# Ranking of routed token–expert pairs: expert-major `chosen`, a masked scan into `upto`, two-matmul `rank`, and pair totals read from the rank bank

A Trainium2 kernel in raw Bass, reviewed for correctness before it was run.

## The reference

~~~python
import numpy as np
import jax
import jax.numpy as jnp
def _softmax(x, axis=-1):
    return jax.nn.softmax(x, axis=axis)
def _gelu(x):
    return jax.nn.gelu(x, approximate=True)
def _silu(x):
    return jax.nn.silu(x)
def _sigmoid(x):
    return jax.nn.sigmoid(x)
def _layernorm(x, axis=-1, eps=1e-05):
    m = jnp.mean(x, axis=axis, keepdims=True)
    v = jnp.var(x, axis=axis, keepdims=True)
    return (x - m) / jnp.sqrt(v + eps)
def _scatter_add(tgt, idx, src, axis=0):
    return tgt.at[idx].add(src)
def _segment_sum(src, seg, n):
    return jax.ops.segment_sum(src, seg, n)
kernel_name = 'mk_cond_seq_d2_seqx_r8_09370b'
def setup_inputs(seed: int=0):
    np.random.seed(seed)
    _w = jnp.asarray
    def _rec_inputs():
        import jax
        import jax.numpy as jnp
        _rk = jax.random.key(seed)
        x = -0.0002928 + 1 * jax.random.normal(jax.random.fold_in(_rk, 1), (64, 32, 128), jnp.float32)
        _lenS = 32 - jax.random.randint(jax.random.fold_in(_rk, 7), (64,), 0, max(1, 32 // 4) + 1, jnp.int32)
        _lenS2 = 32 - jax.random.randint(jax.random.fold_in(_rk, 8), (64,), 0, max(1, 32 // 4) + 1, jnp.int32)
        itok_B_0_7 = jax.random.randint(jax.random.fold_in(_rk, 11), (64,), 0, 8, jnp.int32)
        itok_B_6_14 = jax.random.randint(jax.random.fold_in(_rk, 12), (64,), 6, 15, jnp.int32)
        return (x, itok_B_0_7, itok_B_6_14)
    x, itok_B_0_7, itok_B_6_14 = _rec_inputs()
    def _L0_cond_setup():
        import jax, jax.numpy as jnp
        import numpy as np
        E, H, I = (8, 128, 512)
        B, S = (4, 128)
        LN_EPS = 1e-12
        key = jax.random.key(seed)
        ks = jax.random.split(key, 8)
        x = jax.random.normal(ks[0], (B, S, H), dtype=jnp.float32)
        expert_idx = jax.random.randint(ks[1], (B,), 0, E, dtype=jnp.int64)
        Wi = jax.random.normal(ks[2], (E, H, I), dtype=jnp.float32) * 0.02
        bi = jnp.zeros((E, I), dtype=jnp.float32)
        Wo = jax.random.normal(ks[3], (E, I, H), dtype=jnp.float32) * 0.02
        bo = jnp.zeros((E, H), dtype=jnp.float32)
        gamma = jnp.ones((E, H), dtype=jnp.float32)
        beta = jnp.zeros((E, H), dtype=jnp.float32)
        return {'input_tensor': x, 'expert_idx': expert_idx, 'Wi': Wi, 'bi': bi, 'Wo': Wo, 'bo': bo, 'gamma': gamma, 'beta': beta}
    _L0_cond_all = _L0_cond_setup()
    _L0_cond_in = {k: v for k, v in _L0_cond_all.items() if k in ('Wi', 'bi', 'Wo', 'bo', 'gamma', 'beta')}
    del _L0_cond_all
    def _L1_cond_setup():
        import jax, jax.numpy as jnp
        import numpy as np
        D = 128
        E = 8
        FF = 512
        TOPK = 2
        S = 32
        SE = 64
        SH = 128
        B, T = (2, 256)
        def _forward(x, subject_ids, ln_g, ln_b, subj_emb, hyp_w1, hyp_b1, hyp_w2, hyp_b2, sty_w1, sty_b1, sty_w2, sty_b2, router_w, exp_w1, exp_b1, exp_w2, exp_b2):
            mu = x.mean(-1, keepdims=True)
            var = x.var(-1, keepdims=True)
            h = (x - mu) * jax.lax.rsqrt(var + 1e-05) * ln_g + ln_b
            m_t = h.mean(1, keepdims=True)
            v_t = h.var(1, keepdims=True)
            h_norm = (h - m_t) * jax.lax.rsqrt(v_t + 1e-08)
            se = subj_emb[subject_ids]
            hyp = jax.nn.relu(se @ hyp_w1 + hyp_b1) @ hyp_w2 + hyp_b2
            sty = jax.nn.relu(hyp @ sty_w1 + sty_b1) @ sty_w2 + sty_b2
            gamma, beta = jnp.split(sty, 2, axis=-1)
            gamma = jax.nn.softplus(gamma) + 1e-08
            h = h_norm * gamma[:, None, :] + beta[:, None, :]
            h_flat = h.reshape(-1, D)
            probs = jax.nn.softmax(h_flat @ router_w, axis=-1)
            gates, idx = jax.lax.top_k(probs, TOPK)
            gates = gates / gates.sum(-1, keepdims=True)
            N = h_flat.shape[0]
            combine = jnp.zeros((N, E), h_flat.dtype).at[jnp.arange(N)[:, None], idx].add(gates)
            hid = jax.nn.relu(jnp.einsum('nd,edf->nef', h_flat, exp_w1) + exp_b1)
            eout = jnp.einsum('nef,efd->ned', hid, exp_w2) + exp_b2
            y = jnp.einsum('ned,ne->nd', eout, combine)
            return x + y.reshape(x.shape)
        key = jax.random.key(seed)
        ks = jax.random.split(key, 16)
        n = lambda k, sh, s=0.02: jax.random.normal(k, sh, dtype=jnp.float32) * s
        return {'x': jax.random.normal(ks[0], (B, T, D), dtype=jnp.float32), 'subject_ids': jax.random.randint(ks[1], (B,), 0, S), 'ln_g': jnp.ones((D,), jnp.float32), 'ln_b': jnp.zeros((D,), jnp.float32), 'subj_emb': n(ks[2], (S, SE)), 'hyp_w1': n(ks[3], (SE, SH), 1.0 / np.sqrt(SE)), 'hyp_b1': jnp.zeros((SH,), jnp.float32), 'hyp_w2': n(ks[4], (SH, SH), 1.0 / np.sqrt(SH)), 'hyp_b2': jnp.zeros((SH,), jnp.float32), 'sty_w1': n(ks[5], (SH, SH // 2), 1.0 / np.sqrt(SH)), 'sty_b1': jnp.zeros((SH // 2,), jnp.float32), 'sty_w2': n(ks[6], (SH // 2, 2 * D), 1.0 / np.sqrt(SH // 2)), 'sty_b2': jnp.zeros((2 * D,), jnp.float32), 'router_w': n(ks[7], (D, E), 1.0 / np.sqrt(D)), 'exp_w1': n(ks[8], (E, D, FF), 1.0 / np.sqrt(D)), 'exp_b1': jnp.zeros((E, FF), jnp.float32), 'exp_w2': n(ks[9], (E, FF, D), 1.0 / np.sqrt(FF)), 'exp_b2': jnp.zeros((E, D), jnp.float32)}
    _L1_cond_all = _L1_cond_setup()
    _L1_cond_in = {k: v for k, v in _L1_cond_all.items() if k in ('ln_g', 'ln_b', 'subj_emb', 'hyp_w1', 'hyp_b1', 'hyp_w2', 'hyp_b2', 'sty_w1', 'sty_b1', 'sty_w2', 'sty_b2', 'router_w', 'exp_w1', 'exp_b1', 'exp_w2', 'exp_b2')}
    del _L1_cond_all
    return {'x': x, 'itok_B_0_7': itok_B_0_7, 'itok_B_6_14': itok_B_6_14, 'L0_cond_Wi': _L0_cond_in['Wi'], 'L0_cond_bi': _L0_cond_in['bi'], 'L0_cond_Wo': _L0_cond_in['Wo'], 'L0_cond_bo': _L0_cond_in['bo'], 'L0_cond_gamma': _L0_cond_in['gamma'], 'L0_cond_beta': _L0_cond_in['beta'], 'L1_cond_ln_g': _L1_cond_in['ln_g'], 'L1_cond_ln_b': _L1_cond_in['ln_b'], 'L1_cond_subj_emb': _L1_cond_in['subj_emb'], 'L1_cond_hyp_w1': _L1_cond_in['hyp_w1'], 'L1_cond_hyp_b1': _L1_cond_in['hyp_b1'], 'L1_cond_hyp_w2': _L1_cond_in['hyp_w2'], 'L1_cond_hyp_b2': _L1_cond_in['hyp_b2'], 'L1_cond_sty_w1': _L1_cond_in['sty_w1'], 'L1_cond_sty_b1': _L1_cond_in['sty_b1'], 'L1_cond_sty_w2': _L1_cond_in['sty_w2'], 'L1_cond_sty_b2': _L1_cond_in['sty_b2'], 'L1_cond_router_w': _L1_cond_in['router_w'], 'L1_cond_exp_w1': _L1_cond_in['exp_w1'], 'L1_cond_exp_b1': _L1_cond_in['exp_b1'], 'L1_cond_exp_w2': _L1_cond_in['exp_w2'], 'L1_cond_exp_b2': _L1_cond_in['exp_b2']}
def reference(x, itok_B_0_7, itok_B_6_14, L0_cond_Wi, L0_cond_bi, L0_cond_Wo, L0_cond_bo, L0_cond_gamma, L0_cond_beta, L1_cond_ln_g, L1_cond_ln_b, L1_cond_subj_emb, L1_cond_hyp_w1, L1_cond_hyp_b1, L1_cond_hyp_w2, L1_cond_hyp_b2, L1_cond_sty_w1, L1_cond_sty_b1, L1_cond_sty_w2, L1_cond_sty_b2, L1_cond_router_w, L1_cond_exp_w1, L1_cond_exp_b1, L1_cond_exp_w2, L1_cond_exp_b2):
    import jax
    import jax.numpy as jnp
    def _L0_cond_ref(input_tensor, expert_idx, Wi, bi, Wo, bo, gamma, beta):
        import jax, jax.numpy as jnp
        import numpy as np
        E, H, I = (8, 128, 512)
        B, S = (4, 128)
        LN_EPS = 1e-12
        Wi_b = Wi[expert_idx]
        bi_b = bi[expert_idx]
        Wo_b = Wo[expert_idx]
        bo_b = bo[expert_idx]
        g_b = gamma[expert_idx]
        be_b = beta[expert_idx]
        h = jax.nn.gelu(jnp.einsum('bsh,bhi->bsi', input_tensor, Wi_b) + bi_b[:, None, :], approximate=False)
        o = jnp.einsum('bsi,bih->bsh', h, Wo_b) + bo_b[:, None, :]
        r = o + input_tensor
        mu = jnp.mean(r, axis=-1, keepdims=True)
        var = jnp.mean(jnp.square(r - mu), axis=-1, keepdims=True)
        y = (r - mu) * jax.lax.rsqrt(var + LN_EPS)
        return y * g_b[:, None, :] + be_b[:, None, :]
    def _L1_cond_ref(x, subject_ids, ln_g, ln_b, subj_emb, hyp_w1, hyp_b1, hyp_w2, hyp_b2, sty_w1, sty_b1, sty_w2, sty_b2, router_w, exp_w1, exp_b1, exp_w2, exp_b2):
        import jax, jax.numpy as jnp
        import numpy as np
        D = 128
        E = 8
        FF = 512
        TOPK = 2
        S = 32
        SE = 64
        SH = 128
        B, T = (2, 256)
        def _forward(x, subject_ids, ln_g, ln_b, subj_emb, hyp_w1, hyp_b1, hyp_w2, hyp_b2, sty_w1, sty_b1, sty_w2, sty_b2, router_w, exp_w1, exp_b1, exp_w2, exp_b2):
            mu = x.mean(-1, keepdims=True)
            var = x.var(-1, keepdims=True)
            h = (x - mu) * jax.lax.rsqrt(var + 1e-05) * ln_g + ln_b
            m_t = h.mean(1, keepdims=True)
            v_t = h.var(1, keepdims=True)
            h_norm = (h - m_t) * jax.lax.rsqrt(v_t + 1e-08)
            se = subj_emb[subject_ids]
            hyp = jax.nn.relu(se @ hyp_w1 + hyp_b1) @ hyp_w2 + hyp_b2
            sty = jax.nn.relu(hyp @ sty_w1 + sty_b1) @ sty_w2 + sty_b2
            gamma, beta = jnp.split(sty, 2, axis=-1)
            gamma = jax.nn.softplus(gamma) + 1e-08
            h = h_norm * gamma[:, None, :] + beta[:, None, :]
            h_flat = h.reshape(-1, D)
            probs = jax.nn.softmax(h_flat @ router_w, axis=-1)
            gates, idx = jax.lax.top_k(probs, TOPK)
            gates = gates / gates.sum(-1, keepdims=True)
            N = h_flat.shape[0]
            combine = jnp.zeros((N, E), h_flat.dtype).at[jnp.arange(N)[:, None], idx].add(gates)
            hid = jax.nn.relu(jnp.einsum('nd,edf->nef', h_flat, exp_w1) + exp_b1)
            eout = jnp.einsum('nef,efd->ned', hid, exp_w2) + exp_b2
            y = jnp.einsum('ned,ne->nd', eout, combine)
            return x + y.reshape(x.shape)
        return _forward(x, subject_ids, ln_g, ln_b, subj_emb, hyp_w1, hyp_b1, hyp_w2, hyp_b2, sty_w1, sty_b1, sty_w2, sty_b2, router_w, exp_w1, exp_b1, exp_w2, exp_b2)
    x = _L0_cond_ref(x, itok_B_0_7, L0_cond_Wi, L0_cond_bi, L0_cond_Wo, L0_cond_bo, L0_cond_gamma, L0_cond_beta)
    x = _L1_cond_ref(x, itok_B_6_14, L1_cond_ln_g, L1_cond_ln_b, L1_cond_subj_emb, L1_cond_hyp_w1, L1_cond_hyp_b1, L1_cond_hyp_w2, L1_cond_hyp_b2, L1_cond_sty_w1, L1_cond_sty_b1, L1_cond_sty_w2, L1_cond_sty_b2, L1_cond_router_w, L1_cond_exp_w1, L1_cond_exp_b1, L1_cond_exp_w2, L1_cond_exp_b2)
    return x
_drawn_inputs = setup_inputs
def setup_inputs(seed=0):
    import zlib
    import numpy as np
    out = dict(_drawn_inputs(seed))
    spreads = {'L0_cond_bi': (0.0, 0.1),
     'L0_cond_bo': (0.0, 0.1),
     'L0_cond_gamma': (1.0, 0.2),
     'L0_cond_beta': (0.0, 0.1),
     'L1_cond_ln_g': (1.0, 0.2),
     'L1_cond_ln_b': (0.0, 0.1),
     'L1_cond_hyp_b1': (0.0, 0.1),
     'L1_cond_hyp_b2': (0.0, 0.1),
     'L1_cond_sty_b1': (0.0, 0.1),
     'L1_cond_sty_b2': (0.0, 0.1),
     'L1_cond_exp_b1': (0.0, 0.1),
     'L1_cond_exp_b2': (0.0, 0.1)}
    factors = {}
    for name, (base, spread) in spreads.items():
        noise = np.random.default_rng([zlib.crc32(name.encode()), seed]).standard_normal(out[name].shape)
        drawn = base * np.exp(spread * noise) if base else spread * noise
        out[name] = jnp.asarray(drawn.astype(out[name].dtype))
    for name, factor in factors.items():
        out[name] = (out[name] * factor).astype(out[name].dtype)
    return out
~~~

## The kernel before

This version passed the check below.

Parts that the change does not touch are left out, as marked.

~~~python
from contextlib import ExitStack
import concourse.bass as bass
from concourse import mybir
F32 = mybir.dt.float32
I32 = mybir.dt.int32
U32 = mybir.dt.uint32
ALU = mybir.AluOpType
ACT = mybir.ActivationFunctionType
AX = mybir.AxisListType
P = 128
class Chain:
    def __init__(self, engine, semaphore):
        self.engine, self.semaphore, self.count = engine, semaphore, 0
    def mark(self, instruction):
        self.count += 1
        instruction.then_inc(self.semaphore, 1)
    def link(self, instruction):
        self.mark(instruction)
        self.join()
    def join(self):
        self.engine.wait_ge(self.semaphore, self.count)
def build(nc, x, expert_of, subject_of, Wi, bi, Wo, bo, gamma, beta, ln_g, ln_b, subj_emb, hyp_w1, hyp_b1,
          hyp_w2, hyp_b2, sty_w1, sty_b1, sty_w2, sty_b2, router_w, exp_w1, exp_b1, exp_w2, exp_b2, out):
    NS, S, D = x.shape
    E, _, FF = Wi.shape
    NU, SE = subj_emb.shape
    SH, SH2 = sty_w1.shape
    N = NS * S
    FT = FF // P
    TT = N // P
    SPT = P // S
    TILES = (2, 4, 4, 4, 2)
    NB, TB = len(TILES), max(TILES)
    TILE_AT = [sum(TILES[:b]) for b in range(NB + 1)]
    C, SB = TB * P, TB * SPT
    assert TILE_AT[NB] * P == N
    K = 2
    assert D == P
    G = SPT
    NW = (NS - E) // G + E
    NW2 = (K * N - E) // P + E
    assert NW % 2 == 0 and G * S == P
    NPAIR = NW // 2
    NP = NW * P
    NWP = -(-NW // 8) * 8
    SURE = (NS - (G - 1) * E) // G
    MOVE = 32
    assert NW - SURE == 12 and NS - (G - 1) * E == SURE * G
    FIRST_BOTH = 9
    def turned_bank(w):
        return 5 if w >= FIRST_BOTH and w % 2 else 2
    RS = 2 * N
    ROW = D + 2
    TRASH = 1 + K * N
    whole2 = lambda blocks: -(-(K * TILE_AT[blocks] * P - E * (P - 1)) // P)
    FIRST = 2
    PHASE_AT = [0] + [whole2(b) for b in range(FIRST, NB)] + [NW2]
    PHASES = [end - begin for begin, end in zip(PHASE_AT, PHASE_AT[1:])]
    LAST = len(PHASES) - 1
    assert PHASES == [5, 8, 8, 18]
    pair_rows = nc.dram_tensor("pair_rows", [E * RS, ROW], F32, kind="Internal").ap()
    y_rows = nc.dram_tensor("y_rows", [NW * P, D], F32, kind="Internal").ap()
    o_rows = nc.dram_tensor("o_rows", [TRASH + (NW2 + E) * P, D], F32, kind="Internal").ap()
    TPP = N // P
# ... lines 65 to 76 left out
    with ExitStack() as ctx:
        def sb(name, shape, dt=F32):
            return ctx.enter_context(nc.sbuf_tensor(name, shape, dt))
        def sem(name):
            return ctx.enter_context(nc.semaphore(name))
        bank = [ctx.enter_context(nc.psum_tensor(f"bank{i}", [P, 512], F32)) for i in range(8)]
# ... lines 83 to 108 left out
        FULL_S, FULL_W, REST_S, REST_W = range(4)
# ... lines 110 to 163 left out
        RING = 8
# ... lines 165 to 176 left out
        COUNT, MEAN, SQUARES = range(3)
        st1 = sb("st1", [P, 3, 2, 3])
        st2 = sb("st2", [P, 3, 2, 3])
        rstd1 = sb("rstd1", [P, 3, 2])
        rstd2 = sb("rstd2", [P, 3, 2])
        centred = sb("centred", [P, C])
        squared = sb("squared", [P, C])
        root = sb("root", [P, SB])
        hf = sb("hf", [P, C])
        top = sb("top", [P, TB, 8])
        top_at = sb("top_at", [P, TB, 8], U32)
        lead = sb("lead", [P, TB])
        gate = sb("gate", [P, TB])
        hot = sb("hot", [P, TB, K, E])
        chosen = sb("chosen", [P, 2, 1 + TB, E])
        slot_part = sb("slot_part", [P, TB, K, E])
        slot_f = sb("slot_f", [P, TB, K])
        slot = sb("slot", [P, TT * K], I32)
        rows = sb("rows", [P, TT, K, ROW])
        counts = sb("counts", [P, 2, E])
        quota = sb("quota", [P, E])
        taken = sb("taken", [P, E])
        taken_round = sb("taken_round", [P, E])
        windows2 = sb("windows2", [P, E])
        reached = sb("reached", [P, E])
        last2 = sb("last2", [P, E])
        left2 = sb("left2", [P, E])
# ... lines 204 to 218 left out
        moved = sb("moved", [P, NW2])
        dest = sb("dest", [P, NW2], I32)
        OUTS = 12
        weighted = sb("weighted", [P, OUTS, D])
        y_all = sb("y_all", [P, TPP * D])
        names = """ids emb_landed layer0_landed bias0_landed layer1_landed layer2_landed style_end_landed subject_id biases params_late wo gains style_bias w2 bias2
            betas consts consts2 consts3 masks pool_own dve_own act_own dve_const
            groups_ready groups_mm place_ready place_mm perm_ready windows_ready words_mm words_ready
            subject_ready slots_ready emb_mm emb_out style_mm style_out small_out sub_mm sub_out xt_mm xt_act xt_dve
            film_mm film_ready idx_mm idx_read bias_mm y_index_ready x_w_ready b1_out rows_numbered
            up_done gelu_done down_done var1 root1 r_read y_ready var2 root2 z_ready z_turned affine
            y_stored time_squared time_var time_root film_done routed tile3_copied rows_copied gates_done
            lead_ready chosen_ready carried filler_ready rank_mm slots_done counts_mm counts_read filled
            win2_ready expert_known win2_mm win2_out
            pairs_turned h_t_ready relu_done down2_done weighted_ready y_all_landed summed out_stored"""
        s = {name: sem(name) for name in names.split()}
        x_landed = [sem(f"x_landed{i}") for i in range(2)]
        ring_landed = [sem(f"ring_landed{i}") for i in range(RING)]
        scattered = [sem(f"scattered{i}") for i in range(NB)]
        pairs_landed = [sem(f"pairs_landed{i}") for i in range(8)]
        o_stored = [sem(f"o_stored{i}") for i in range(OUTS)]
        o_landed = [sem(f"o_landed{i}") for i in range(4)]
        block = ctx.enter_context(nc.Block())
        ROUND = 12582912.0
        ROUND4 = 4 * ROUND
# ... lines 244 to 247 left out
        def expert_at(engine, words, w, step):
            return engine.snap(words[w // 8] // E ** (w % 8) % E * step, min_val=0, max_val=(E - 1) * step)
        def tokens_at(engine, words, w):
            if w < SURE:
                return slice(w * P, (w + 1) * P)
            i, k = divmod(w - SURE, 4)
            start = engine.snap(words[i] // MOVE ** k % MOVE * S + (w * G - MOVE + 1) * S, min_val=0, max_val=w * P)
            return bass.ds(start, P)
        X_PARTS = ((0, 4), (4, 4), (8, 4), (12, 2), (14, 2))
        def sorted_part(i, n):
            at = bank[min(i, 3)][:, 0:n * P] if i < 4 else bank[4][:, 2 * P:4 * P]
            return at.rearrange("p (j n h) -> p j n h", j=n, h=2)
        def phase_of(w):
            return next(h for h in range(LAST + 1) if w < PHASE_AT[h + 1])
        def load_word2(engine, words, w):
            h = phase_of(w)
            i, k = divmod(w - PHASE_AT[h], 8)
            if k == 0:
                words[h, i] = engine.value_load(expert_words[0:1, h, i:i + 1], min_val=0, max_val=E ** 8 - 1)
        def expert2_at(engine, words, w, step):
            h = phase_of(w)
            i, k = divmod(w - PHASE_AT[h], 8)
            return engine.snap(words[h, i] // E ** k % E * step, min_val=0, max_val=(E - 1) * step)
        def ring_use(q):
            return ring_landed[q % RING], 16 * (q // RING + 1)
        @block.sync
        def _(sp):
            sp.dma_start(ids[:], expert_of.partition_broadcast(E)).then_inc(s["ids"], 16)
            sp.dma_start(hw1[:], hyp_w1).then_inc(s["layer0_landed"], 16)
            x_steps = x.rearrange("n (t h) d -> n h t d", h=2)
            for i in range(2):
                for h in range(2):
                    sp.dma_start(x_s[h::2, i * 8:(i + 1) * 8, :], x_steps[:, h, i * 8:(i + 1) * 8, :]).then_inc(x_landed[i], 16)
            def load_wo(e):
                sp.dma_start(wo_sb[:, e * FF:(e + 1) * FF].rearrange("p (t d) -> p t d", t=FT),
                             Wo[e].rearrange("(t p) d -> p t d", p=P)).then_inc(s["wo"], 16)
# ... lines 284 to 311 left out
            def store_filler():
                sp.wait_ge(s["filler_ready"], 1)
                sp.dma_start(pair_rows.rearrange("(e r) c -> r e c", e=E)[0:P], filler[:]).then_inc(s["filled"], 16)
            first_row = {}
            def load_window(w):
# ... lines 317 to 320 left out
            def load_pairs(w):
                if w in PHASE_AT:
                    for b in range(FIRST) if w == 0 else (PHASE_AT.index(w) + FIRST - 1,):
                        sp.wait_ge(scattered[b], 16 * TILES[b] * K)
                if w >= 8:
                    sp.wait_ge(s["weighted_ready"], w - 7)
# ... lines 327 to 432 left out
        def _(pool):
            own = Chain(pool, s["pool_own"])
            G_ = nc.gpsimd
            def count(dst, pattern, base=0, step=0):
                return G_.iota(dst, pattern=pattern, base=base, channel_multiplier=step,
                               allow_small_or_imprecise_dtypes=True)
            count(iota_diag[:], [[1, P]], step=-1).then_inc(s["consts"], 1)
            count(iota_part[:], [[1, 1]], step=1).then_inc(s["consts"], 1)
            G_.memset(ones[:], 1.0).then_inc(s["consts"], 1)
            count(iota_row[:], [[1, P]]).then_inc(s["consts"], 1)
            G_.memset(half_col[:], 0.5).then_inc(s["consts"], 1)
            pool.dma_start(sw1[:], sty_w1).then_inc(s["layer2_landed"], 16)
            pool.dma_start(cols[0:SH2, SB1:SB1 + 1], col(sty_b1)).then_inc(s["layer2_landed"], 16)
# ... lines 446 to 449 left out
            for k in range(8):
                G_.memset(win_weight[:, 0:NWP].rearrange("p (a b) -> p a b", b=8)[:, :, k], float(E ** k))\
                    .then_inc(s["consts2"], 1)
            for k in range(4):
                G_.memset(win_weight[:, NWP:].rearrange("p (a b) -> p a b", b=4)[:, :, k], float(MOVE ** k))\
                    .then_inc(s["consts2"], 1)
            G_.memset(word_offset[:, 0:3], 0.0).then_inc(s["consts2"], 1)
            G_.memset(word_offset[:, 3:6], float(MOVE ** 4 - 1)).then_inc(s["consts2"], 1)
            pool.dma_start(subject_ids[:], col(subject_of).unsqueeze(1).to_broadcast([NS, 2, 1])).then_inc(s["subject_id"], 16)
            for dst, src in ((b1_r[:], exp_b1), (rw_ident[:, 0:E], router_w), (cols[:, LG:LG + 1], col(ln_g)),
                             (cols[:, LB:LB + 1], col(ln_b))):
                pool.dma_start(dst, src).then_inc(s["params_late"], 16)
            pool.wait_ge(s["perm_ready"], 1)
            G_.memset(x_t[:, N:NP], 0.0).then_inc(s["consts3"], 1)
            own.link(G_.memset(part_of_quarter[:], 0.0))
            own.link(G_.memset(sample_mean[:], 0.0))
            for q in range(SPT):
                part = slice(q * S, (q + 1) * S)
                own.link(count(part_of_quarter[:, q, part], [[0, S]], step=S // 2))
                own.link(count(part_in_sample[part, :], [[1, 1]], step=1))
                own.link(G_.memset(sample_mean[part, part], 1.0 / S))
            G_.memset(minus_half[:], -0.5).then_inc(s["consts3"], 1)
            count(iota_expert[:], [[1, E]]).then_inc(s["masks"], 1)
            count(taken[:], [[RS // P, E]]).then_inc(s["masks"], 1)
            G_.memset(passed[:, 0:1], 1.0).then_inc(s["masks"], 1)
            G_.memset(passed[:, E:E + 1], 0.0).then_inc(s["masks"], 1)
            count(expert_base[:], [[RS, E]]).then_inc(s["masks"], 1)
            count(trash[:], [[P, NW2]], base=TRASH, step=1).then_inc(s["masks"], 1)
            count(part128[:], [[1, 1]], step=P).then_inc(s["masks"], 1)
            for k in range(8):
                G_.memset(pack_weight[:, :, k], float(E ** k)).then_inc(s["masks"], 1)
            own.link(G_.memset(chosen[:, 0, 0, :], 0.0))
            count(chosen[0:1, 0, 0, :], [[RS, E]]).then_inc(s["masks"], 1)
            own.link(G_.memset(filler[:], 0.0))
            count(filler[:, :, D], [[P, E]], base=TRASH + NW2 * P, step=1).then_inc(s["filler_ready"], 1)
            def root1(p):
                pool.wait_ge(s["var1"], p + 1)
                v = rstd1[:, p % 3, :]
                G_.tensor_tensor(v, v, minus_half[:, 0:2], ALU.pow).then_inc(s["root1"], 1)
            def root2(p):
                pool.wait_ge(s["var2"], p + 1)
                v = rstd2[:, p % 3, :]
                G_.tensor_tensor(v, v, minus_half[:, 0:2], ALU.pow).then_inc(s["root2"], 1)
            def root_time(b):
                pool.wait_ge(s["time_var"], b + 1)
                G_.tensor_tensor(root[:, 0:TILES[b] * SPT], root[:, 0:TILES[b] * SPT], minus_half[:, 0:TILES[b] * SPT], ALU.pow).then_inc(s["time_root"], 1)
            def scatter(b, first, last):
                for i in range(first, last):
                    if i == 0:
                        pool.wait_ge(s["rows_numbered"], 2)
                        pool.wait_ge(s["filled"], 16)
                        pool.wait_ge(s["slots_done"], b + 1)
                        pool.wait_ge(s["rows_copied"], b + 1)
                        pool.wait_ge(s["tile3_copied"], b + 1)
                        pool.wait_ge(s["gates_done"], 2 * (b + 1))
                    t, k = divmod(i, K)
                    at = TILE_AT[b] * K + i
                    pool.indirect_dma_start(pair_rows, bass.IndirectOffsetOnAxis(slot[:, at:at + 1], 0),
                                            rows[:, TILE_AT[b] + t, k, :], None).then_inc(scattered[b], 16)
            def store_out(w):
# ... lines 510 to 572 left out
        def _(dve):
            own = Chain(dve, s["dve_own"])
            V = nc.vector
# ... lines 576 to 581 left out
            own.mark(V.tensor_scalar(rw_ident[:, E:], iota_diag[:], 0.0, None, ALU.is_equal))
            V.tensor_scalar(tri[:], iota_diag[:], 0.0, None, ALU.is_gt).then_inc(s["dve_const"], 1)
            dve.wait_ge(s["consts"], 2)
            own.link(V.tensor_scalar(odd_part[:, 0:1], iota_part[:], 0.5, -0.25, ALU.mult, ALU.add))
# ... lines 586 to 607 left out
            V.scalar_tensor_tensor(place_of[:], place_part[:].unsqueeze(2).to_broadcast([E, NS, 2]), 2.0,
                                   of_expert[:].unsqueeze(2).to_broadcast([E, NS, 2]), ALU.mult, ALU.mult).then_inc(s["place_ready"], 1)
            own.link(V.tensor_tensor(full_end[:], before[FULL_W], each_of[:, FULL_W:FULL_W + 1], ALU.add))
            own.mark(V.tensor_scalar(win_before[:], iota8, full_end[:, 0:1], None, ALU.is_lt))
# ... lines 612 to 646 left out
            V.tensor_tensor(slot_of[:], gap_rest[:].unsqueeze(2).to_broadcast([E, NS, 2]),
                            of_expert[:].unsqueeze(2).to_broadcast([E, NS, 2]), ALU.mult).then_inc(s["slots_ready"], 1)
            sort_x(2, 8, 4)
            load_start(dve, starts, 1)
# ... lines 651 to 664 left out
                    V.tensor_scalar(x_w[:, w, :], x_t[:, tokens_at(dve, starts, w)], bo_c[:, w:w + 1], None, ALU.add)\
                        .then_inc(s["x_w_ready"], 1)
            def film_tables():
                dve.wait_ge(s["style_out"], 6)
                own.link(V.scalar_tensor_tensor(soft[:, 0, :], sty[:, 0:D], 0.0, soft[:, 1, :], ALU.max, ALU.add))
                V.tensor_scalar(sty[:, 0:D], soft[:, 0, :], 1e-8, None, ALU.add).then_inc(s["film_ready"], 1)
            def late_constants():
                dve.wait_ge(s["consts3"], 2)
                V.tensor_tensor(cmat[:], ident[:], sample_mean[:], ALU.subtract).then_inc(s["dve_const"], 1)
                dve.wait_ge(s["params_late"], 4 * 16)
                V.tensor_scalar(cols[:, LBN:LBN + 1], cols[:, LB:LB + 1], -1.0 / S ** 0.5, None, ALU.mult)\
                    .then_inc(s["dve_const"], 1)
                dve.wait_ge(s["masks"], 16)
                own.link(V.tensor_tensor(pack_mat[:], ident[:, 0:40].rearrange("p (a b) -> p a b", b=8), pack_weight[:],
                                         ALU.mult))
                V.tensor_reduce(pack_col[:], pack_mat[:], AX.X, ALU.add).then_inc(s["dve_const"], 1)
                own.link(V.tensor_scalar(taken_round[:], taken[:], ROUND, None, ALU.add))
            def number_rows():
                dve.wait_ge(s["idx_mm"], 1)
                own.mark(V.tensor_scalar(row_number[:], bank[7][:, 128:128 + TT], part_in_sample[:, 0:1], None, ALU.add))
                V.scalar_tensor_tensor(y_index[:], bank[7][:, 160:161], 2.0, odd_part[:, 0:1], ALU.mult, ALU.add)\
                    .then_inc(s["y_index_ready"], 1)
                V.tensor_copy(b1_c[:], bank[7][:, 192:192 + FT * E].rearrange("p (f e) -> p e f", f=FT))\
                    .then_inc(s["b1_out"], 1)
                own.join()
                V.tensor_scalar(rows[:, :, 0, D], row_number[:], float(K), 1.0, ALU.mult, ALU.add).then_inc(s["rows_numbered"], 1)
                V.tensor_scalar(rows[:, :, 1, D], row_number[:], float(K), 2.0, ALU.mult, ALU.add).then_inc(s["rows_numbered"], 1)
            def moments(p, both, st, var, eps):
                own.link(V.bn_stats(st[:, p % 3].rearrange("p h c -> p (h c)"), both.rearrange("p (h d) -> p d h", h=2)))
                return V.tensor_scalar(var[:, p % 3, :], st[:, p % 3, :, SQUARES], 1.0 / D, eps, ALU.mult, ALU.add)
            def residual(p, h):
                return bank[3 + p % 2][:, h * D:(h + 1) * D]
            def moments1(p):
                dve.wait_ge(s["down_done"], 2 * p + 2)
                moments(p, bank[3 + p % 2][:, 0:2 * D], st1, rstd1, 1e-12).then_inc(s["var1"], 1)
            def gain_of(i, w):
                return (gamma_all, beta_all)[i][:, bass.ds(expert_at(dve, experts, w, D), D)]
            def shift(p):
                if p == 0:
# ... lines 704 to 726 left out
            def var_time(b):
                n = TILES[b] * SPT
                dve.wait_ge(s["time_squared"], b + 1)
                own.link(V.tensor_reduce(root[:, 0:n], samples(squared[:, 0:n * S]), AX.X, ALU.add))
                V.tensor_scalar(root[:, 0:n], root[:, 0:n], 1e-8, None, ALU.add).then_inc(s["time_var"], 1)
            def film(b):
                n, at = TILES[b] * SPT, TILE_AT[b] * SPT
                dve.wait_ge(s["time_root"], b + 1)
                if b == 0:
                    dve.wait_ge(s["small_out"], 3)
                own.link(V.tensor_tensor(root[:, 0:n], root[:, 0:n], film_a[:, at:at + n], ALU.mult))
                own.link(V.scalar_tensor_tensor(samples(centred[:, 0:n * S]), samples(h0_t[:, at * S:(at + n) * S]),
                                                cols[:, LB:LB + 1], each(root[:, 0:n], n), ALU.subtract, ALU.mult))
                if b:
                    dve.wait_ge(s["routed"], b)
                V.tensor_tensor(samples(hf[:, 0:n * S]), samples(centred[:, 0:n * S]), each(film_b[:, at:at + n], n), ALU.add)\
                    .then_inc(s["film_done"], 1)
            def choose(b):
                n = TILES[b]
                logits = lambda t: bank[6][:, t * (E + D):t * (E + D) + E] if t < n - 1 else bank[7][:, 0:E]
                dve.wait_ge(s["routed"], b + 1)
                for t in range(n):
                    own.mark(V.max(top[:, t, :], logits(t)))
                own.join()
                for t in range(n):
                    own.mark(V.max_index(top_at[:, t, :], top[:, t, :], logits(t)))
                if b:
                    dve.wait_ge(s["gates_done"], 2 * b)
                V.tensor_tensor(lead[:, 0:n], top[:, 0:n, 0], top[:, 0:n, 1], ALU.subtract).then_inc(s["lead_ready"], 1)
                own.join()
                own.link(V.tensor_tensor(hot[:, 0:n], iota_expert[:].unsqueeze(1).unsqueeze(1).to_broadcast([P, n, K, E]),
                                         top_at[:, 0:n, 0:K].unsqueeze(3).to_broadcast([P, n, K, E]), ALU.is_equal))
                V.tensor_tensor(chosen[:, b % 2, 1:1 + n, :], hot[:, 0:n, 0, :], hot[:, 0:n, 1, :], ALU.add)\
                    .then_inc(s["chosen_ready"], 1)
            def place_pairs(b):
                n, at = TILES[b], TILE_AT[b] * K
                dve.wait_ge(s["rank_mm"], b + 1)
                rank = bank[7][:, 144:144 + n * E].rearrange("p (t e) -> p t e", e=E)
                own.link(V.tensor_tensor(slot_part[:, 0:n], hot[:, 0:n], rank.unsqueeze(2).to_broadcast([P, n, K, E]), ALU.mult))
                own.link(V.tensor_reduce(slot_f[:, 0:n], slot_part[:, 0:n], AX.X, ALU.add))
                V.tensor_copy(slot[:, at:at + n * K], slot_f[:, 0:n].rearrange("p t k -> p (t k)")).then_inc(s["slots_done"], 1)
                V.tensor_reduce(chosen[:, (b + 1) % 2, 0, :], chosen[:, b % 2, 0:1 + n].rearrange("p t e -> p e t"), AX.X, ALU.add)\
                    .then_inc(s["carried"], 1)
            def plan(h):
                last = h == LAST
                dve.wait_ge(s["counts_mm"], h + 1)
                ends = bank[7][:, 192:192 + E]
                own.mark(V.tensor_scalar(quota[:], ends, (P - 1) / 2.0 * (1 if last else -1), 1.0 / P, ALU.add, ALU.mult))
                V.scalar_tensor_tensor(counts[:, 1, :], ends, float(P), expert_base[:], ALU.subtract, ALU.max)\
                    .then_inc(s["counts_read"], 1)
                own.join()
                own.link(V.scalar_tensor_tensor(windows2[:], quota[:], ROUND, taken_round[:], ALU.add, ALU.subtract))
                own.mark(V.tensor_tensor_scan(last2[:], ones[:, 0:E], windows2[:], 0.0, ALU.mult, ALU.add))
                own.link(V.tensor_tensor(reached[:], windows2[:], taken[:], ALU.add))
                own.mark(V.tensor_scalar(passed[:, 1:E], last2[:, 0:E - 1], iota_part[:, 0:1], None, ALU.is_le))
                own.link(V.tensor_tensor(counts[:, 0, :], last2[:], reached[:], ALU.subtract))
                own.link(V.tensor_tensor(hot2[:], passed[:, 0:E], passed[:, 1:E + 1], ALU.subtract))
                dve.wait_ge(s["counts_read"], h + 1)
                own.mark(V.tensor_tensor(picked[:], counts[:], hot2[:].unsqueeze(1).to_broadcast([P, 2, E]), ALU.mult))
                V.tensor_reduce(expert2[:], passed[:, 1:E], AX.X, ALU.add).then_inc(s["expert_known"], 1)
                own.join()
                own.link(V.tensor_reduce(base2[:], picked[:], AX.X, ALU.add))
                own.link(V.scalar_tensor_tensor(from2[:], base2[:, 0:1], -float(P), part128[:], ALU.mult, ALU.add))
                begin = V.tensor_tensor(row2[:], from2[:], base2[:, 1:2], ALU.min)
# ... lines 791 to 794 left out
            def keep_plan(h):
                n, at = PHASES[h], PHASE_AT[h]
                dve.wait_ge(s["win2_mm"], h + 1)
                own.mark(V.tensor_copy(row_table[:, at:at + n], bank[7][0:1, 208:208 + n]))
                if h == LAST:
                    own.mark(V.tensor_scalar(kept[:], bank[7][:, 256:256 + n], iota_part[:, 0:1], None, ALU.is_le))
                V.tensor_copy(expert_words[:, h, :], bank[7][0:1, 240:245]).then_inc(s["win2_out"], 1)
                if h < LAST:
# ... lines 803 to 971 left out
        def _(act):
            A = nc.scalar
# ... lines 974 to 980 left out
            act.wait_ge(s["consts"], 3)
            A.activation(table_call[:], ones[:, 0:1], ACT.Exp).then_inc(s["act_own"], 1)
            act.wait_ge(s["bias0_landed"], 16)
            layer(0, hyp_t[:], SH, ACT.Relu, cols[:, HB1:HB1 + 1])
# ... lines 985 to 1027 left out
            def copy_rows(b):
                n, at = TILES[b], TILE_AT[b]
                act.wait_ge(s["routed"], b + 1)
                act.wait_ge(s["lead_ready"], b + 1)
                A.copy(rows[:, at + n - 1, :, 0:D], bank[7][:, E:E + D].unsqueeze(1).to_broadcast([P, K, D]))\
                    .then_inc(s["tile3_copied"], 1)
# ... lines 1034 to 1036 left out
            def gates(b):
                n, at = TILES[b], TILE_AT[b]
                act.wait_ge(s["lead_ready"], b + 1)
                A.activation(gate[:, 0:n], lead[:, 0:n], ACT.Tanh, scale=0.5).then_inc(s["act_own"], 1)
                act.wait_ge(s["act_own"], 4 + b)
# ... lines 1042 to 1139 left out
        def _(pe):
            T = nc.tensor
# ... lines 1142 to 1145 left out
            def style(n, lhs, rhs, rows_):
                if n:
                    pe.wait_ge(s["style_out"], n)
                mm(bank[7][0:rows_, n * NU:(n + 1) * NU], lhs, rhs, start=True, stop=True).then_inc(s["style_mm"], 1)
            def sort_x(t):
                i = next(i for i, (first, n) in enumerate(X_PARTS) if first <= t < first + n)
# ... lines 1152 to 1167 left out
            mm(bank[4][0:E, 0:4], tri[0:E, 0:E], each_of[:], start=True, stop=False)
            mm(bank[4][0:E, 2:4], ones[0:E, 0:E], each_of[:, 0:2], start=False, stop=True).then_inc(s["groups_mm"], 1)
            idle_products(2)
            pe.wait_ge(s["layer0_landed"], 16)
# ... lines 1172 to 1175 left out
            mm(bank[4][:, 16:17], place_of[:].rearrange("e n h -> e (n h)"), ones[0:E, 0:1],
               start=True, stop=True).then_inc(s["place_mm"], 1)
            idle_products(1)
            pe.wait_ge(s["layer1_landed"], 2 * 16)
# ... lines 1180 to 1183 left out
            mm(bank[4][0:1, 24:27], iota_part[0:E, 0:1], win_sum[:, 0:3], start=True, stop=True)
            mm(bank[4][0:1, 27:30], rest_base[:], win_sum[:, 3:6], start=True, stop=True).then_inc(s["words_mm"], 1)
            for t in range(1, 6):
                sort_x(t)
# ... lines 1188 to 1192 left out
            pe.wait_ge(s["style_end_landed"], 16)
            mm(bank[7][0:NU, 4 * NU:4 * NU + 2 * D], sty_t[:], sw2[:], start=True, stop=True).then_inc(s["style_mm"], 1)
            pe.wait_ge(s["biases"], 2 * 16)
            for ft in range(FT):
                mm(bank[5][:, ft * NWP:(ft + 1) * NWP], bi_r[:, ft * P:(ft + 1) * P], win_hot[:], start=True, stop=True)
            mm(bank[5][:, FT * NWP:(FT + 1) * NWP], bo_r[:], win_hot[:], start=True, stop=True).then_inc(s["bias_mm"], 1)
            for t in range(8, S // 2):
                sort_x(t)
            def sort_subjects():
                pe.wait_ge(s["subject_ready"], 1)
                mm(bank[6][0:NU, 64:64 + NS], hot_subject[:], perm, start=True, stop=True).then_inc(s["sub_mm"], 1)
            def sort_film():
                pe.wait_ge(s["film_ready"], 1)
# ... lines 1206 to 1258 left out
            def turn_z(p):
# ... lines 1260 to 1265 left out
                for h in range(2):
                    last = mm(bank[5][:, h * P:(h + 1) * P], z[:, p % 2, h, :], cmat[:], start=True, stop=True)
                last.then_inc(s["z_turned"], 1)
            def route(b):
# ... lines 1270 to 1274 left out
                else:
                    pe.wait_ge(s["lead_ready"], b)
                    pe.wait_ge(s["tile3_copied"], b)
                    pe.wait_ge(s["rows_copied"], b)
                    pe.wait_ge(s["slots_done"], b)
                    if b >= FIRST:
                        pe.wait_ge(s["win2_out"], b - FIRST + 1)
                for t in range(TILES[b]):
                    dst = bank[6][:, t * (E + D):(t + 1) * (E + D)] if t < TILES[b] - 1 else bank[7][:, 0:E + D]
                    last = mm(dst, hf[:, t * P:(t + 1) * P], rw_ident[:], start=True, stop=True)
                last.then_inc(s["routed"], 1)
            def rank(b):
                pe.wait_ge(s["chosen_ready"], b + 1)
                pe.wait_ge(s["tile3_copied"], b + 1)
                n = TILES[b]
                at = bank[7][:, 144:144 + n * E]
                taken = chosen[:, b % 2, 0:1 + n].rearrange("p t e -> p (t e)")
                mm(at, tri[:], taken[:, E:], start=True, stop=False)
                for t in range(1, n):
                    mm(at[:, t * E:], ones[:], taken[:, E:(n - t + 1) * E], start=False, stop=False)
                mm(at.rearrange("p (t e) -> p t e", e=E), ones[:], chosen[:, b % 2, 0, :].unsqueeze(1).to_broadcast([P, n, E]),
                   start=False, stop=True).then_inc(s["rank_mm"], 1)
            def count_pairs(h):
                pe.wait_ge(s["carried"], FIRST + h)
                mm(bank[7][:, 192:192 + E], ones[:], chosen[:, (FIRST + h) % 2, 0, :], start=True, stop=True).then_inc(s["counts_mm"], 1)
            def turn_plan(h):
                pe.wait_ge(s["win2_ready"], h + 1)
                pe.wait_ge(s["expert_known"], h + 1)
                pe.wait_ge(s["dve_const"], 5)
                mm(bank[7][0:1, 208:208 + PHASES[h]], row2[:], ident[:, 0:PHASES[h]], start=True, stop=True)
                if h == LAST:
                    mm(bank[7][:, 256:256 + PHASES[h]], skipped[:].to_broadcast([P, P]), ident[:, 0:PHASES[h]],
                       start=True, stop=True)
                mm(bank[7][0:1, 240:245], expert2[:], pack_col[:], start=True, stop=True).then_inc(s["win2_mm"], 1)
            words2 = {}
            def turn_pairs(w):
                pe.wait_ge(pairs_landed[w % 8], 16 * (w // 8 + 1))
# ... lines 1312 to 1318 left out
            def up2(w):
# ... lines 1320 to 1325 left out
                for ft in range(FT):
                    last = mm(bank[w % 2][:, ft * P:(ft + 1) * P], win_w[:, (NW + w) % RING, ft * P:(ft + 1) * P],
                              h_t[:, w % 3, :], start=True, stop=True)
                last.then_inc(s["up_done"], 1)
            def down2(w):
# ... lines 1331 to 1371 left out
            up(11)
            down(10)
            rank(0)
            up(12)
            down(11)
            up(13)
            route(1)
            down(12)
            down(13)
            rank(1)
            turn_z(3)
            up(14)
            count_pairs(0)
            turn_z(4)
            up(15)
            up(16)
            down(14)
            down(15)
            turn_plan(0)
            down(16)
            up(17)
            up(18)
            down(17)
            turn_z(5)
            route(2)
            up(19)
            down(18)
            rank(2)
            up(20)
            turn_z(6)
            count_pairs(1)
            down(19)
            turn_z(7)
            up(21)
            turn_z(8)
            down(20)
            turn_pairs(0)
            down(21)
            turn_pairs(1)
            turn_plan(1)
            up2(0)
            turn_pairs(2)
            up2(1)
# ... lines 1415 to 1418 left out
            route(3)
            down2(2)
            turn_pairs(4)
            up2(3)
            rank(3)
            up2(4)
            turn_z(9)
            down2(3)
            turn_pairs(5)
            down2(4)
            turn_pairs(6)
            up2(5)
            count_pairs(2)
            turn_pairs(7)
            up2(6)
            down2(5)
            turn_z(10)
            turn_pairs(8)
            up2(7)
            down2(6)
            turn_pairs(9)
            turn_plan(2)
            turn_pairs(10)
            up2(8)
            down2(7)
            down2(8)
            up2(9)
            turn_pairs(11)
            turn_pairs(12)
            up2(10)
            down2(9)
            route(4)
            down2(10)
            up2(11)
            rank(4)
            up2(12)
            turn_pairs(13)
            turn_pairs(14)
            count_pairs(3)
            down2(11)
            up2(13)
            turn_pairs(15)
            up2(14)
            turn_pairs(16)
            down2(12)
            turn_plan(3)
            up2(15)
            down2(13)
            for w in range(14, NW2):
                if w + 3 < NW2:
                    turn_pairs(w + 3)
# ... lines 1470 to 1472 left out
_INS = ['x', 'itok_B_0_7', 'itok_B_6_14', 'L0_cond_Wi', 'L0_cond_bi', 'L0_cond_Wo', 'L0_cond_bo', 'L0_cond_gamma',
# ... lines 1474 to 1476 left out
def kernel(**inputs):
# ... lines 1478 to 1480 left out
    from concourse.bass_utils import run_bass_kernel_spmd as _run
    nc = _bacc.Bacc("TRN2", target_bir_lowering=False, num_devices=1)
    arrays, args = {}, []
    for name in _INS:
        a = _np.ascontiguousarray(inputs[name])
        arrays[f"in_{name}_dram"] = a
        args.append(nc.dram_tensor(f"in_{name}_dram", a.shape, _mybir.dt.from_np(a.dtype), kind="ExternalInput").ap())
    args.append(nc.dram_tensor("out_0_dram", inputs["x"].shape, _mybir.dt.float32, kind="ExternalOutput").ap())
# ... lines 1489 to 1492 left out
~~~

## The change

The change shortens the tensor-engine work that numbers each routed pair within its expert. The vector engine now makes a running sum over tiles for each expert with one `tensor_tensor_scan`, which the 0/1 mask `keeps` restarts at every expert's carry. `rank` then needs only a ones-matmul over `upto` and a triangular matmul over the tile columns. The extra last column of the ones-matmul is the total per expert, so `count_pairs` and its semaphores go, and the next batch's carry becomes a copy out of `upto`.

~~~diff
--- before.py
+++ after.py
@@ -187,9 +187,11 @@
         top_at = sb("top_at", [P, TB, 8], U32)
         lead = sb("lead", [P, TB])
         gate = sb("gate", [P, TB])
         hot = sb("hot", [P, TB, K, E])
-        chosen = sb("chosen", [P, 2, 1 + TB, E])
+        chosen = sb("chosen", [P, 2, E * (1 + TB)])
+        upto = sb("upto", [P, E * (1 + TB)])
+        keeps = sb("keeps", [P, 2, E * (1 + TB)])
         slot_part = sb("slot_part", [P, TB, K, E])
         slot_f = sb("slot_f", [P, TB, K])
         slot = sb("slot", [P, TT * K], I32)
         rows = sb("rows", [P, TT, K, ROW])
@@ -227,9 +229,9 @@
             subject_ready slots_ready emb_mm emb_out style_mm style_out small_out sub_mm sub_out xt_mm xt_act xt_dve
             film_mm film_ready idx_mm idx_read bias_mm y_index_ready x_w_ready b1_out rows_numbered
             up_done gelu_done down_done var1 root1 r_read y_ready var2 root2 z_ready z_turned affine
             y_stored time_squared time_var time_root film_done routed tile3_copied rows_copied gates_done
-            lead_ready chosen_ready carried filler_ready rank_mm slots_done counts_mm counts_read filled
+            lead_ready chosen_ready filler_ready rank_mm slots_done counts_read filled
             win2_ready expert_known win2_mm win2_out
             pairs_turned h_t_ready relu_done down2_done weighted_ready y_all_landed summed out_stored"""
         s = {name: sem(name) for name in names.split()}
         x_landed = [sem(f"x_landed{i}") for i in range(2)]
@@ -267,8 +269,12 @@
         def expert2_at(engine, words, w, step):
             h = phase_of(w)
             i, k = divmod(w - PHASE_AT[h], 8)
             return engine.snap(words[h, i] // E ** k % E * step, min_val=0, max_val=(E - 1) * step)
+        def by_expert(v, b):
+            return v[:, 0:E * (1 + TILES[b])].rearrange("p (e t) -> p e t", e=E)
+        def rank_of(b):
+            return by_expert(bank[7][:, 144:144 + E * (1 + TB)], b)
         def ring_use(q):
             return ring_landed[q % RING], 16 * (q // RING + 1)
         @block.sync
         def _(sp):
@@ -477,10 +483,14 @@
             count(trash[:], [[P, NW2]], base=TRASH, step=1).then_inc(s["masks"], 1)
             count(part128[:], [[1, 1]], step=P).then_inc(s["masks"], 1)
             for k in range(8):
                 G_.memset(pack_weight[:, :, k], float(E ** k)).then_inc(s["masks"], 1)
-            own.link(G_.memset(chosen[:, 0, 0, :], 0.0))
-            count(chosen[0:1, 0, 0, :], [[RS, E]]).then_inc(s["masks"], 1)
+            first_carry = by_expert(chosen[:, 0], 0)[:, :, 0]
+            own.link(G_.memset(first_carry, 0.0))
+            count(first_carry[0:1], [[RS, E]]).then_inc(s["masks"], 1)
+            own.link(G_.memset(keeps[:], 1.0))
+            for i, b in enumerate((0, 1)):
+                G_.memset(by_expert(keeps[:, i], b)[:, :, 0], 0.0).then_inc(s["masks"], 1)
             own.link(G_.memset(filler[:], 0.0))
             count(filler[:, :, D], [[P, E]], base=TRASH + NW2 * P, step=1).then_inc(s["filler_ready"], 1)
             def root1(p):
                 pool.wait_ge(s["var1"], p + 1)
@@ -673,9 +683,9 @@
                 V.tensor_tensor(cmat[:], ident[:], sample_mean[:], ALU.subtract).then_inc(s["dve_const"], 1)
                 dve.wait_ge(s["params_late"], 4 * 16)
                 V.tensor_scalar(cols[:, LBN:LBN + 1], cols[:, LB:LB + 1], -1.0 / S ** 0.5, None, ALU.mult)\
                     .then_inc(s["dve_const"], 1)
-                dve.wait_ge(s["masks"], 16)
+                dve.wait_ge(s["masks"], 18)
                 own.link(V.tensor_tensor(pack_mat[:], ident[:, 0:40].rearrange("p (a b) -> p a b", b=8), pack_weight[:],
                                          ALU.mult))
                 V.tensor_reduce(pack_col[:], pack_mat[:], AX.X, ALU.add).then_inc(s["dve_const"], 1)
                 own.link(V.tensor_scalar(taken_round[:], taken[:], ROUND, None, ALU.add))
@@ -755,23 +765,26 @@
                 V.tensor_tensor(lead[:, 0:n], top[:, 0:n, 0], top[:, 0:n, 1], ALU.subtract).then_inc(s["lead_ready"], 1)
                 own.join()
                 own.link(V.tensor_tensor(hot[:, 0:n], iota_expert[:].unsqueeze(1).unsqueeze(1).to_broadcast([P, n, K, E]),
                                          top_at[:, 0:n, 0:K].unsqueeze(3).to_broadcast([P, n, K, E]), ALU.is_equal))
-                V.tensor_tensor(chosen[:, b % 2, 1:1 + n, :], hot[:, 0:n, 0, :], hot[:, 0:n, 1, :], ALU.add)\
-                    .then_inc(s["chosen_ready"], 1)
+                own.link(V.tensor_tensor(by_expert(chosen[:, b % 2], b)[:, :, 1:].rearrange("p e t -> p t e"),
+                                         hot[:, 0:n, 0, :], hot[:, 0:n, 1, :], ALU.add))
+                V.tensor_tensor_scan(upto[:, 0:E * (1 + n)], keeps[:, int(n == TB), 0:E * (1 + n)], chosen[:, b % 2, 0:E * (1 + n)],
+                                     0.0, ALU.mult, ALU.add).then_inc(s["chosen_ready"], 1)
             def place_pairs(b):
                 n, at = TILES[b], TILE_AT[b] * K
                 dve.wait_ge(s["rank_mm"], b + 1)
-                rank = bank[7][:, 144:144 + n * E].rearrange("p (t e) -> p t e", e=E)
+                rank = rank_of(b)[:, :, 0:n].rearrange("p e t -> p t e")
                 own.link(V.tensor_tensor(slot_part[:, 0:n], hot[:, 0:n], rank.unsqueeze(2).to_broadcast([P, n, K, E]), ALU.mult))
                 own.link(V.tensor_reduce(slot_f[:, 0:n], slot_part[:, 0:n], AX.X, ALU.add))
                 V.tensor_copy(slot[:, at:at + n * K], slot_f[:, 0:n].rearrange("p t k -> p (t k)")).then_inc(s["slots_done"], 1)
-                V.tensor_reduce(chosen[:, (b + 1) % 2, 0, :], chosen[:, b % 2, 0:1 + n].rearrange("p t e -> p e t"), AX.X, ALU.add)\
-                    .then_inc(s["carried"], 1)
+                if b + 1 < NB:
+                    own.mark(V.tensor_copy(by_expert(chosen[:, (b + 1) % 2], b + 1)[:, :, 0], by_expert(upto, b)[:, :, n]))
             def plan(h):
                 last = h == LAST
-                dve.wait_ge(s["counts_mm"], h + 1)
-                ends = bank[7][:, 192:192 + E]
+                b = FIRST - 1 + h
+                dve.wait_ge(s["rank_mm"], b + 1)
+                ends = rank_of(b)[:, :, TILES[b]]
                 own.mark(V.tensor_scalar(quota[:], ends, (P - 1) / 2.0 * (1 if last else -1), 1.0 / P, ALU.add, ALU.mult))
                 V.scalar_tensor_tensor(counts[:, 1, :], ends, float(P), expert_base[:], ALU.subtract, ALU.max)\
                     .then_inc(s["counts_read"], 1)
                 own.join()
@@ -1286,18 +1299,11 @@
             def rank(b):
                 pe.wait_ge(s["chosen_ready"], b + 1)
                 pe.wait_ge(s["tile3_copied"], b + 1)
                 n = TILES[b]
-                at = bank[7][:, 144:144 + n * E]
-                taken = chosen[:, b % 2, 0:1 + n].rearrange("p t e -> p (t e)")
-                mm(at, tri[:], taken[:, E:], start=True, stop=False)
-                for t in range(1, n):
-                    mm(at[:, t * E:], ones[:], taken[:, E:(n - t + 1) * E], start=False, stop=False)
-                mm(at.rearrange("p (t e) -> p t e", e=E), ones[:], chosen[:, b % 2, 0, :].unsqueeze(1).to_broadcast([P, n, E]),
-                   start=False, stop=True).then_inc(s["rank_mm"], 1)
-            def count_pairs(h):
-                pe.wait_ge(s["carried"], FIRST + h)
-                mm(bank[7][:, 192:192 + E], ones[:], chosen[:, (FIRST + h) % 2, 0, :], start=True, stop=True).then_inc(s["counts_mm"], 1)
+                mm(rank_of(b), ones[:], by_expert(upto, b), start=True, stop=False)
+                mm(rank_of(b)[:, :, 0:n], tri[:], by_expert(chosen[:, b % 2], b)[:, :, 1:], start=False, stop=True)\
+                    .then_inc(s["rank_mm"], 1)
             def turn_plan(h):
                 pe.wait_ge(s["win2_ready"], h + 1)
                 pe.wait_ge(s["expert_known"], h + 1)
                 pe.wait_ge(s["dve_const"], 5)
@@ -1380,9 +1386,8 @@
             down(13)
             rank(1)
             turn_z(3)
             up(14)
-            count_pairs(0)
             turn_z(4)
             up(15)
             up(16)
             down(14)
@@ -1398,9 +1403,8 @@
             down(18)
             rank(2)
             up(20)
             turn_z(6)
-            count_pairs(1)
             down(19)
             turn_z(7)
             up(21)
             turn_z(8)
@@ -1427,9 +1431,8 @@
             turn_pairs(5)
             down2(4)
             turn_pairs(6)
             up2(5)
-            count_pairs(2)
             turn_pairs(7)
             up2(6)
             down2(5)
             turn_z(10)
@@ -1453,9 +1456,8 @@
             rank(4)
             up2(12)
             turn_pairs(13)
             turn_pairs(14)
-            count_pairs(3)
             down2(11)
             up2(13)
             turn_pairs(15)
             up2(14)
~~~

## The check

The check is the build for the chip, then a run in the instruction-level simulator with its race detector on. The run must end, and the outputs must be finite and agree with the reference within bounds. The ways it can end:

A. it passes
B. a data race: two accesses to the same memory (SBUF, PSUM or DRAM) that nothing orders, a PSUM bank conflict among them
C. a semaphore race: a wait that different increments can meet, or an increment or clear that is not ordered with a wait and can change what the wait sees
D. deadlock or hang: instructions wait on each other for ever, whether the build finds the cycle, the simulator stops, or the run times out
E. NaN or inf turns up in an output or on the way
F. wrong values: finite, but they differ from the reference by more than the check allows
G. a read of memory that was never written or still holds another tile's data, or an access out of bounds
H. the build refuses the kernel: no space, an operand or instruction that the hardware rules do not allow, or a check of the builder such as low-precision accumulation
I. the chip stops the program with an error

## The review, before the run

**Arithmetic.** `upto[e,t]` is the carry plus tiles 0..t-1, because `keeps` is 0 at t=0 and 1 elsewhere. The ones-matmul sums it over partitions. The `tri` matmul adds the within-tile rank to columns 0..n-1 from `[:, :, 1:]`. Column n is the carry plus all n tiles, which is what `count_pairs` produced from the next carry. `plan(h)` uses `b = FIRST - 1 + h`, so b runs 1..4, matching the old `carried >= FIRST + h`. The base `RS*e` on partition 0 survives through the carry. All values are integers fp32 holds exactly.

**Layouts.** Strides are 3 for n=2 (b=0,4) and 5 for n=4 (b=1,2,3). `int(n == TB)` picks the mask built with the same stride. The carry copy reads with stride `1+TILES[b]` and writes with stride `1+TILES[b+1]`. Each scan covers 24 or 40 elements. Column 0 comes from Pool (b=0) or the carry copy, the rest from `choose`, so nothing unwritten is read.

**`upto`, single-buffered.** This deserves the least trust.
- The scan of b+1 must follow PE's read in `rank(b)` and the carry copy in `place_pairs(b)`.
- `choose(b+1)` waits on `routed >= b+2`, and `route(b+1)` waits on `slots_done >= b+1`. So `place_pairs(b)` must precede it on DVE.
- `place_pairs(b)` waits on `rank_mm >= b+1`, which closes the PE read.
- The carry copy is `own.mark`ed, and the joins in `choose(b+1)` cover it before the scan. They also order the carry write before the scan reads it.
- The copy's own read of `upto` is ordered by `chosen_ready`, PE, then `rank_mm`.

**`chosen`, two halves.** `place_pairs(b)` overwrites the half of batch b-1, possibly with another stride. `rank(b-1)` has finished by then, since `rank_mm >= b+1` has been seen. `chosen_ready` moved to the scan, but the preceding write is linked, so PE's read of `chosen` is covered too.

**Bank 7.** The rank region grows to columns 144..183. It clears the route output 0..135, the plan rows at 208 and the words at 240. `ends` now lives in the rank region, so `rank(b+1)` must not overwrite it early. `route(b+1)` waits on `win2_out >= b+1-FIRST+1 = h+1`, given by `keep_plan(h)` after `plan(h)`. `turn_plan(h)` waits on `win2_ready` and `expert_known`, and the latter follows DVE's `counts_read` wait. The old `counts_mm` wait put `place_pairs(b)` before `plan(h)` on DVE, and that order is untouched. No visible PE write to bank 7 lies between `rank(b)` and those reads.

**Written bits.** The first matmul starts over all 1+n columns. The second accumulates on a stepped subset whose bits are set. The Trainium skill's PSUM page says `last_mm` has no observable effect on hardware, so on the chip column n without `stop` is readable. The `groups_mm` pair, whose `stop` product writes only columns 2:4, is an existing precedent.

**Semaphore counts.** `masks`: 7 before `pack_weight`, 8 from it, 1 iota, 2 mask columns, total 18, equal to the new wait. The full `keeps` memset is linked before its zero columns. All four `count_pairs` calls are gone. `plan` now waits on an earlier PE event than before, so no new cycle arises.

**Operands.** The broadcast rank keeps three free dimensions. The scan's inputs all start at partition 0. Odd matmul widths (3, 5) already occurred. SBUF grows by 480 bytes per partition.

**Residual risk.** Omitted code might have leaned on the ordering through `carried` or `counts_mm`, or read columns 176..183 or 192..199. The visible users all have explicit waits.

Chances: A 90%, B 3%, C 1%, D 1%, E 1%, F 2%, G 1%, H 1%, I 0%.

Forecast: A

## The result

The version passed the check. It also gave the right result on a Trainium2 chip.

## Which parts matter

Each of these was run through the same check:

- the change without its part at lines 677 to 760 (from `dve.wait_ge(s["masks"], 16)`) of the kernel before: was refused by the build ("IndexError: too many indices for AP: access pattern is 3-dimensional, but 4 were indexed /   line 1489, in kernel: build(nc, *args) /   line 582, in build: @block.vector")
- the change without its part at lines 1290 to 1384 (from `at = bank[7][:, 144:144 + n * E]`) of the kernel before: was refused by the build ("ValueError: Input dims and shape must have the same length. input_dims = [["p"], ["t"], ["e"]], input_shape = [128, 3] /   line 1499, in kernel: build(nc, *args) /   line 1152, in build: @block.tensor")

## Why

The version passed, so its orders and values held in that run. The two runs with a part left out were both refused by the build. They show only that the parts belong together: the old choice of experts indexes `chosen[:, b % 2, 1:1 + n, :]`, and `chosen` now has three dimensions. The old `rank` rearranges `chosen[:, b % 2, 0:1 + n]`, which for n = 2 has shape `[128, 3]`. Neither run reached the simulator, so the reasons below are read from the code.

**`upto` has one buffer.** PE reads it in `rank(b)`, and DVE reads it again in the carry copy of `place_pairs(b)`. The next scan is in `choose(b+1)`, behind `dve.wait_ge(s["routed"], b + 1)` for that trip. `route(b+1)` in turn waits until `slots_done` reaches b+1. `place_pairs(b)` raises that count only after `dve.wait_ge(s["rank_mm"], b + 1)`, so PE has finished reading. The copy is `own.mark`ed, and a later `own.join()` in `choose(b+1)` covers it before the scan. If `choose(b+1)` stood before `place_pairs(b)` in DVE's program, these waits would close a cycle. So `place_pairs(b)` comes first there, and DVE's own wait on `rank_mm` is what orders the scan after PE's read.

**`chosen` before the scan.** The sum of the two `hot` slices is now under `own.link`, so it completes before the scan reads it. The Trainium skill's VectorE page says that DVE's pipeline drain does not make a same-engine read after write safe, so the link is needed. Moving `chosen_ready` to the scan still covers PE's read of `chosen`, because the linked write comes first.

**The mask.** The scan runs through all experts in one line, and a zero in `keeps` restarts it at each carry. The carries lie 3 columns apart for n = 2 and 5 apart for n = 4. `enumerate((0, 1))` builds one mask of each kind, and `int(n == TB)` selects the matching one. One shared mask would have restarted at the wrong columns and given wrong slots (not run). The memset of ones is linked before the zero columns. `masks` now reaches 7 + 8 + 1 + 2 = 18, which is the new wait. At the old 16 that wait would no longer have covered the two zero columns (not run).

**The total column.** `ones.T @ upto` fills 1+n columns per expert, with `start=True`. The `tri` product then adds to columns 0..n-1 only. Column n is therefore the carry plus all n tiles, summed over partitions. The old `count_pairs(h)` computed the same number from the carry of batch FIRST+h, and `b = FIRST - 1 + h` names the batch that produced it. That the product with `stop` does not write column n did no harm in the passing run.

**Life of the rank columns.** `plan(h)` reads `ends` from the rank region, which the next `rank` overwrites. `route(b+1)` waits for `win2_out` to reach h+1, and `keep_plan(h)` raises that after `plan(h)` on DVE. `turn_plan(h)` writes the same bank. It waits on `expert_known`, which DVE raises only after both reads of `ends` are joined or waited for through `counts_read`. The widest rank region is 144..183, clear of the route output at 0..135 and the plan rows at 208.

**Not settled.** No run isolates any one of these orders, the mask choice or the count of 18. Lines left out above could hold further orders.

## On a chip

This version also gave the right result on a Trainium2 chip, so the chip's handling of this accumulation was right at least in that run. The Trainium skill's PSUM page says that a group whose written bits are cleared by another group's first matmul gives wrong numbers with no error, so a comparison with the reference, as was made here, is what would expose it. Nothing shown covers other inputs or repeated runs on the chip.

## The review in hindsight

The forecast was right. The deciding step was the chain for the single `upto` buffer: `routed`, then `slots_done`, then `rank_mm`, plus the join over the marked copy. The review followed it from batch b to batch b+1 and derived DVE's program order from the waits, since that order is in the lines left out. It also recounted `masks` to 18 and found the `win2_out` wait that keeps `ends` alive.

One closing step was weak. "Odd matmul widths (3, 5) already occurred" is true of other products, such as `bank[7][0:1, 240:245]`. It does not speak to what is new here, which is an accumulating product whose PSUM output has gaps, `rank_of(b)[:, :, 0:n]`. The earlier paragraph on written bits is the argument that carries that place: the first product covers every column, so the stepped second one only adds. The `groups_mm` pair it cites supports the columns that the `stop` product does not write, but shows a contiguous subset.

## What to carry to other kernels

When a buffer that every trip writes has a single slot, walk from the next write back to each reader and name the wait or join that covers it, on other engines and on the same one. When a result moves into a region that a later trip overwrites, find the wait that holds back the overwrite until the last new reader is done. When a mask or carry has a stride that depends on the trip, check that producer, mask and consumer use the same stride. When a semaphore gains increments, recount its total against every wait on it.
